# Split the X tile's loads and stores into three channel parts with per-part store semaphores, and move the layer-1 statistics matmul one pair earlier

A Trainium2 kernel in raw Bass, reviewed for correctness before it was run.

## The reference

~~~python
import numpy as np
import jax
import jax.numpy as jnp
def _softmax(x, axis=-1):
    return jax.nn.softmax(x, axis=axis)
def _gelu(x):
    return jax.nn.gelu(x, approximate=True)
def _silu(x):
    return jax.nn.silu(x)
def _sigmoid(x):
    return jax.nn.sigmoid(x)
def _layernorm(x, axis=-1, eps=1e-5):
    m = jnp.mean(x, axis=axis, keepdims=True)
    v = jnp.var(x, axis=axis, keepdims=True)
    return (x - m) / jnp.sqrt(v + eps)
def _scatter_add(tgt, idx, src, axis=0):
    return tgt.at[idx].add(src)
def _segment_sum(src, seg, n):
    return jax.ops.segment_sum(src, seg, n)
kernel_name = 'mk_conv_preact_d2_conv_nchw384_e41d68'
def setup_inputs(seed: int = 0):
    np.random.seed(seed)
    _w = jnp.asarray
    def _rec_inputs():
        import jax
        import jax.numpy as jnp
        _gk = jax.random.key(seed)
        x = -0.0001476 + 0.9999 * jax.random.normal(jax.random.fold_in(_gk, 1), (32, 384, 56, 56), jnp.float32)
        return x
    x = _rec_inputs()
    def _L0_conv_setup():
        import jax, jax.numpy as jnp
        import numpy as np
        from jax import lax
        B, C, H, W = (32, 384, 56, 56)
        key = jax.random.key(seed)
        k1, k2, k3, k4 = jax.random.split(key, 4)
        x = jax.random.normal(k1, (B, C, H, W), dtype=jnp.float32)
        pe = 0.02 * jax.random.normal(k2, (1, C, H, 1), dtype=jnp.float32)
        fan_in = H
        bound = 1.0 / np.sqrt(fan_in)
        weight = jax.random.uniform(k3, (C, 1, H, 1), dtype=jnp.float32, minval=-bound, maxval=bound)
        bias = jax.random.uniform(k4, (C,), dtype=jnp.float32, minval=-bound, maxval=bound)
        return {'x': x, 'pe': pe, 'weight': weight, 'bias': bias}
    _L0_conv_all = _L0_conv_setup()
    _L0_conv_in = {k: v for k, v in _L0_conv_all.items() if k in ('pe', 'weight', 'bias', )}
    del _L0_conv_all
    def _L1_conv_setup():
        import jax, jax.numpy as jnp
        import numpy as np
        from jax import lax
        C = 384
        key = jax.random.key(seed)
        k1, k2 = jax.random.split(key)
        x = jax.random.normal(k1, (16, C, 128, 128), dtype=jnp.float32)
        k = jax.random.normal(k2, (C, 1, 3, 3), dtype=jnp.float32)
        return {'x': x, 'k': k}
    _L1_conv_all = _L1_conv_setup()
    _L1_conv_in = {k: v for k, v in _L1_conv_all.items() if k in ('k', )}
    del _L1_conv_all
    return {
        "x": x,
        "L0_conv_pe": _L0_conv_in["pe"],
        "L0_conv_weight": _L0_conv_in["weight"],
        "L0_conv_bias": _L0_conv_in["bias"],
        "L1_conv_k": _L1_conv_in["k"],
    }
def reference(x, L0_conv_pe, L0_conv_weight, L0_conv_bias, L1_conv_k):
    import jax
    import jax.numpy as jnp
    def _L0_conv_ref(x, pe, weight, bias):
        import jax, jax.numpy as jnp
        import numpy as np
        from jax import lax
        B, C, H, W = (32, 384, 56, 56)
        xp = x + pe
        x_cat = jnp.concatenate([xp, xp[:, :, :H - 1, :]], axis=2)
        out = lax.conv_general_dilated(x_cat, weight, window_strides=(1, 1), padding='VALID', dimension_numbers=('NCHW', 'OIHW', 'NCHW'), feature_group_count=C)
        return out + bias[None, :, None, None]
    def _L1_conv_ref(x, k):
        import jax, jax.numpy as jnp
        import numpy as np
        from jax import lax
        C = 384
        return lax.conv_general_dilated(x, k, window_strides=(1, 1), padding=((1, 1), (1, 1)), rhs_dilation=(1, 1), dimension_numbers=('NCHW', 'OIHW', 'NCHW'), feature_group_count=C)
    def _gn(v, G=32, eps=1e-5):
        B_, C_, H_, W_ = v.shape
        g = v.reshape(B_, G, C_ // G, H_, W_)
        m = jnp.mean(g, axis=(2, 3, 4), keepdims=True)
        s = jnp.var(g, axis=(2, 3, 4), keepdims=True)
        return ((g - m) / jnp.sqrt(s + eps)).reshape(v.shape)
    def _ln_c(v, eps=1e-6):
        m = jnp.mean(v, axis=1, keepdims=True)
        s = jnp.var(v, axis=1, keepdims=True)
        return (v - m) / jnp.sqrt(s + eps)
    def _ln_t(v, eps=1e-5):
        m = jnp.mean(v, axis=-1, keepdims=True)
        s = jnp.var(v, axis=-1, keepdims=True)
        return (v - m) / jnp.sqrt(s + eps)
    def _to_tokens(v):
        B_, C_, H_, W_ = v.shape
        return v.reshape(B_, C_, H_ * W_).transpose(0, 2, 1)
    def _from_tokens(t, like):
        B_, C_, H_, W_ = like.shape
        return t.transpose(0, 2, 1).reshape(B_, C_, H_, W_)
    x = x + _L0_conv_ref(_gn(x), L0_conv_pe, L0_conv_weight, L0_conv_bias)
    x = x + _L1_conv_ref(_gn(x), L1_conv_k)
    return x
_drawn_inputs = setup_inputs
def setup_inputs(seed=0):
    import zlib
    import numpy as np
    out = dict(_drawn_inputs(seed))
    spreads = {}
    factors = {'L0_conv_pe': 5.497}
    for name, (base, spread) in spreads.items():
        noise = np.random.default_rng([zlib.crc32(name.encode()), seed]).standard_normal(out[name].shape)
        drawn = base * np.exp(spread * noise) if base else spread * noise
        out[name] = jnp.asarray(drawn.astype(out[name].dtype))
    for name, factor in factors.items():
        out[name] = (out[name] * factor).astype(out[name].dtype)
    return out
~~~

## The kernel before

This version passed the check below.

~~~python
from contextlib import ExitStack
import concourse.bass as bass
from concourse import mybir
P_ODD = 64
ROWS = 56
KP = P_ODD + ROWS
CG = 12
NB = 16
V = 28
N = NB * V
VP = V + 2
NCH = 384
NGROUP = NCH // CG
HALVES = 2
UNITS = NGROUP * HALVES
BANK = 512
EPS = 1e-5
PAIRS = CG // 2
NX = 4
ACT_IMAGES = 8
W_DMAS = 5
F32 = mybir.dt.float32
ALU = mybir.AluOpType
ACT = mybir.ActivationFunctionType
def residual_convs(nc, x_h, t0_h, bias_h, t1_h, pe_h, out_h):
    with ExitStack() as ctx:
        def sb(name, shape):
            return ctx.enter_context(nc.sbuf_tensor(name, shape, F32))
        def ps(name, shape):
            return ctx.enter_context(nc.psum_tensor(name, shape, F32))
        def sem(name):
            return ctx.enter_context(nc.semaphore(name))
        X = [sb(f"X{k}", [128, CG, NB, V]) for k in range(NX)]
        XN0 = sb("XN0", [128, CG, N + 1])
        XN1 = [sb(f"XN1_{k}", [128, CG, NB, VP]) for k in range(2)]
        W0 = [sb(f"W0_{k}", [128, CG, KP]) for k in range(2)]
        W1 = [sb(f"W1_{k}", [128, CG, 4, P_ODD]) for k in range(2)]
        PE = sb("PE", [128, NCH])
        ST = [[sb(f"ST{l}_{k}", [128, NB, 6]) for k in range(2)] for l in range(2)]
        SUM = [sb(f"SUM{l}", [128, NB, 6]) for l in range(2)]
        TMP = [sb(f"TMP{l}", [128, NB, 3]) for l in range(2)]
        MSQ = [sb(f"MSQ{l}", [128, NB]) for l in range(2)]
        VAR = [sb(f"VAR{l}", [128, NB]) for l in range(2)]
        SCALE = [sb(f"SCALE{l}", [128, 2, NB]) for l in range(2)]
        SHIFT = [sb(f"SHIFT{l}", [128, 2, NB]) for l in range(2)]
        AVG = sb("AVG", [128, KP])
        SKIP = ctx.enter_context(nc.sbuf_tensor("SKIP", [128, ACT_IMAGES, 2, CG, V], mybir.dt.bfloat16))
        POWER = sb("POWER", [128, NB])
        conv0 = [ps(f"conv0_{k}", [128, BANK]) for k in range(3)]
        conv1 = [ps(f"conv1_{k}", [128, 2, BANK]) for k in range(2)]
        sums = ps("sums", [128, 2, NB * 6])
        x_loaded = [sem(f"x_loaded{k}") for k in range(NX)]
        x_stored = [sem(f"x_stored{k}") for k in range(NX)]
        w_loaded = [sem(f"w_loaded{k}") for k in range(2)]
        pe_loaded = sem("pe_loaded")
        x_cleared = [sem(f"x_cleared{k}") for k in range(NX)]
        w_cleared = [sem(f"w_cleared{k}") for k in range(2)]
        xn1_cleared = sem("xn1_cleared")
        st0_cleared = sem("st0_cleared")
        pe_filled = sem("pe_filled")
        avg_filled = sem("avg_filled")
        power_filled = sem("power_filled")
        stats_done = [sem(f"stats{l}_done") for l in range(2)]
        squares_done = [sem(f"squares{l}_done") for l in range(2)]
        sums_done = [sem(f"sums{l}_done") for l in range(2)]
        sums_copied = [sem(f"sums{l}_copied") for l in range(2)]
        norm_step = [sem(f"norm{l}_step") for l in range(2)]
        pool_passed = sem("pool_passed")
        norm_ready = [sem(f"norm{l}_ready") for l in range(2)]
        xn_ready = [sem(f"xn{l}_ready") for l in range(2)]
        conv0_done = sem("conv0_done")
        x1_done = sem("x1_done")
        conv1_done = sem("conv1_done")
        x2_done = sem("x2_done")
        block = ctx.enter_context(nc.Block())
        def after(u, n):
            return (u[0] + (u[1] + n) // NX, (u[1] + n) % NX)
        def count(u, each=1, more=0):
            return u[0] * (NX * each) + (u[1] * each + more)
        def slots(eng, slot):
            slot((-1, 3))
            slot((0, 0))
            with eng.Fori(0, (UNITS - NX) // NX) as m:
                for r in range(1, NX + 1):
                    slot((m + r // NX, r % NX), body=True)
            for r in range(1, NX):
                slot((UNITS // NX - 1, r))
        def known(u, body):
            return UNITS // 2 if body else NX * u[0] + u[1]
        def exists(u, n, body):
            return 0 <= known(u, body) + n < UNITS
        @block.sync
        def _(sp):
            def load_x(u):
                k = u[1]
                row = x_h[count(u)]
                sp.dma_start(X[k][0:ROWS].rearrange("p c b v -> p (c b v)"), row[0]).then_inc(x_loaded[k], 16)
                sp.dma_start(X[k][P_ODD:KP].rearrange("p c b v -> p (c b v)"), row[1]).then_inc(x_loaded[k], 16)
            def load_w(g, j):
                done = w_loaded[j]
                sp.dma_start(W0[j][0:ROWS, :, 0:ROWS], t0_h[g]).then_inc(done, 16)
                sp.dma_start(W0[j][P_ODD:KP, :, P_ODD:KP], t0_h[g]).then_inc(done, 16)
                sp.dma_start(W0[j][ROWS:ROWS + 1, :, :], bias_h[g]).then_inc(done, 16)
                sp.dma_start(W1[j][0:ROWS, :, 1:4, :].rearrange("p c s i -> p c (s i)"),
                             t1_h[g][:, :, 0:3, :].rearrange("p c s i -> p c (s i)")).then_inc(done, 16)
                sp.dma_start(W1[j][P_ODD:KP, :, 0:3, :].rearrange("p c s i -> p c (s i)"),
                             t1_h[g][:, :, 1:4, :].rearrange("p c s i -> p c (s i)")).then_inc(done, 16)
            def store(u):
                k = u[1]
                sp.wait_ge(x2_done, count(u, PAIRS, PAIRS))
                row = out_h[count(u)]
                sp.dma_start(row[0], X[k][0:ROWS].rearrange("p c b v -> p (c b v)")).then_inc(x_stored[k], 16)
                sp.dma_start(row[1], X[k][P_ODD:KP].rearrange("p c b v -> p (c b v)")).then_inc(x_stored[k], 16)
            def store_and_reload(u):
                store(u)
                if u[1] % 2:
                    load_w(u[0] * 2 + (u[1] // 2 + 2), u[1] // 2)
                sp.wait_ge(x_stored[u[1]], 32 * u[0] + 32)
                load_x(after(u, NX))
            sp.wait_ge(x_cleared[0], 2)
            load_x((0, 0))
            sp.wait_ge(pe_filled, 1)
            sp.dma_start(PE[0:ROWS, :], pe_h).then_inc(pe_loaded, 16)
            sp.dma_start(PE[P_ODD:KP, :], pe_h).then_inc(pe_loaded, 16)
            sp.wait_ge(w_cleared[0], 2)
            load_w(0, 0)
            for k in range(1, NX):
                sp.wait_ge(x_cleared[k], 1)
                load_x((0, k))
                if k == 1:
                    sp.wait_ge(w_cleared[1], 2)
                    load_w(1, 1)
            with sp.Fori(0, UNITS // NX - 1) as m:
                for r in range(NX):
                    store_and_reload((m, r))
            for r in range(NX):
                store((UNITS // NX - 1, r))
            for k in range(NX):
                sp.wait_ge(x_stored[k], 32 * (UNITS // NX))
        @block.vector
        def _(dve):
            nc.vector.memset(X[0][:, 0:PAIRS], 0.0).then_inc(x_cleared[0], 1)
            for k in range(2):
                nc.vector.memset(W0[k][:], 0.0).then_inc(w_cleared[k], 1)
                nc.vector.memset(W1[k][:], 0.0).then_inc(w_cleared[k], 1)
            def statistics(l, u, body, images):
                for b in images:
                    if b == (0 if l else ACT_IMAGES):
                        if l == 0:
                            dve.wait_ge(x_loaded[u[1]], 32 * u[0] + 32)
                        else:
                            dve.wait_ge(x1_done, count(u, CG, CG))
                        if known(u, body) >= 2:
                            dve.wait_ge(sums_done[l], count(u, 1, -1))
                    last = nc.vector.bn_stats(ST[l][u[1] % 2][0:KP, b, :], X[u[1]][0:KP, :, b, :])
                    if b == NB - 1:
                        last.then_inc(stats_done[l], 1)
            def add_conv0(u, c):
                bank = conv0[c % 3]
                dve.wait_ge(conv0_done, count(u, CG, c + 1))
                x = X[u[1]][0:KP, c].rearrange("p b v -> p (b v)")
                nc.vector.scalar_tensor_tensor(out=x, in0=bank[0:KP, 0:N], scalar=bank[0:KP, N:N + 1], in1=x,
                                               op0=ALU.add, op1=ALU.add).then_inc(x1_done, 1)
            def add_conv1(u, j):
                dve.wait_ge(conv1_done, count(u, PAIRS, j + 1))
                x = X[u[1]][0:KP, 2 * j:2 * j + 2].rearrange("p c b v -> p c (b v)")
                nc.vector.tensor_tensor(x, conv1[j % 2][0:KP, :, 0:N], x, ALU.add).then_inc(x2_done, 1)
            def slot(u, body=False):
                if exists(u, 1, body):
                    for c in range(CG):
                        add_conv0(after(u, 1), c)
                for j in range(PAIRS):
                    if j < 3 and exists(u, 1, body):
                        statistics(1, after(u, 1), body, range(NB * j // 3, NB * (j + 1) // 3))
                    if j >= 3 and exists(u, 3, body):
                        n = NB - ACT_IMAGES
                        statistics(0, after(u, 3), body,
                                   range(ACT_IMAGES + n * (j - 3) // 3, ACT_IMAGES + n * (j - 2) // 3))
                    if exists(u, 0, body):
                        add_conv1(u, j)
            dve.wait_ge(st0_cleared, 2)
            for k in range(2):
                statistics(0, (0, k), False, range(ACT_IMAGES, NB))
                if k == 0:
                    nc.vector.memset(X[2][:], 0.0).then_inc(x_cleared[2], 1)
            slots(dve, slot)
        def sum_statistics(pe, l, u, body):
            pe.wait_ge(squares_done[l], count(u, 1, 1))
            if l == 0 and known(u, body) == 1:
                pe.wait_ge(sums_copied[0], 1)
            elif l == 0 and known(u, body) >= 2:
                pe.wait_ge(sums_copied[1], count(u, 1, -1))
            elif l == 1 and exists(u, 1, body):
                pe.wait_ge(sums_copied[0], count(u, 1, 2))
            elif l == 1:
                pe.wait_ge(sums_copied[1], count(u))
            nc.tensor.matmul(sums[0:KP, l, :], AVG[0:KP, :],
                             ST[l][u[1] % 2][0:KP].rearrange("p b s -> p (b s)"),
                             start=True, stop=True).then_inc(sums_done[l], 1)
        @block.tensor
        def _(pe):
            def layer0(u, body, c):
                g = (u[1] // 2) % 2
                if c == 0:
                    pe.wait_ge(xn_ready[0], count(u, 1, 1))
                    pe.wait_ge(w_loaded[g], 16 * W_DMAS * u[0] + 16 * W_DMAS)
                if known(u, body) * CG + c >= 3:
                    pe.wait_ge(x1_done, count(u, CG, c - 2))
                nc.tensor.matmul(conv0[c % 3][0:KP, 0:N + 1], W0[g][0:KP, c, :], XN0[0:KP, c, :],
                                 start=True, stop=True).then_inc(conv0_done, 1)
            def layer1(u, body, j):
                g = (u[1] // 2) % 2
                if j == 0:
                    pe.wait_ge(xn_ready[1], count(u, 1, 1))
                if known(u, body) * PAIRS + j >= 2:
                    pe.wait_ge(x2_done, count(u, PAIRS, j - 1))
                for i in range(2):
                    c = 2 * j + i
                    even = conv1[j % 2][0:P_ODD, i, 0:N]
                    odd = conv1[j % 2][P_ODD:KP, i, 0:N]
                    for part in range(2):
                        for out, side in ((even, 0), (odd, 1)):
                            last = nc.tensor.matmul(out, W1[g][0:KP, c, 2 * side + part, 0:out.shape[0]],
                                                    XN1[u[1] % 2][0:KP, c, :, side + part:side + part + V],
                                                    start=part == 0, stop=part == 1)
                last.then_inc(conv1_done, 1)
            def slot(u, body=False):
                if exists(u, 1, body):
                    for c in range(CG):
                        layer0(after(u, 1), body, c)
                        if c == 3 and exists(u, 2, body):
                            sum_statistics(pe, 0, after(u, 2), body)
                for j in range(PAIRS):
                    if exists(u, 0, body):
                        layer1(u, body, j)
                    if j == 3 and exists(u, 1, body):
                        sum_statistics(pe, 1, after(u, 1), body)
            pe.wait_ge(avg_filled, 3)
            sum_statistics(pe, 0, (0, 0), False)
            pe.wait_ge(xn1_cleared, 2)
            pe.wait_ge(pe_loaded, 32)
            slots(pe, slot)
        @block.scalar
        def _(act):
            def squares(l, u):
                first = ACT_IMAGES if l == 0 else 0
                st = ST[l][u[1] % 2][0:KP, first:].rearrange("p b (a s) -> p b a s", a=2)
                act.wait_ge(stats_done[l], count(u, 1, 1))
                nc.scalar.activation(st[:, :, :, 0], st[:, :, :, 1], ACT.Square,
                                     scale=float(CG * V / 2) ** 0.5).then_inc(squares_done[l], 1)
            def statistics0(u, body, images):
                for b in images:
                    if b == 0:
                        act.wait_ge(x_loaded[u[1]], 32 * u[0] + 32)
                        if known(u, body) >= 2:
                            act.wait_ge(sums_done[0], count(u, 1, -1))
                        if known(u, body) >= 1:
                            act.wait_ge(squares_done[0], count(u))
                    x = X[u[1]][0:KP, :, b, :]
                    st = ST[0][u[1] % 2]
                    nc.scalar.activation(SKIP[0:KP, b, 0], x, ACT.Square, accum_out=st[0:KP, b, 0:1])
                    nc.scalar.activation(SKIP[0:KP, b, 1], x, ACT.Copy, scale=2.0 / (CG * V),
                                         accum_out=st[0:KP, b, 1:2])
            def copy_sums(l, u, body):
                act.wait_ge(sums_done[l], count(u, 1, 1))
                if known(u, body) >= 1:
                    act.wait_ge(norm_ready[l], count(u))
                nc.scalar.activation(SUM[l][0:KP].rearrange("p b s -> p (b s)"), sums[0:KP, l, :],
                                     ACT.Copy).then_inc(sums_copied[l], 1)
            def normalise(u, body, images):
                for b in images:
                    if b == 0:
                        act.wait_ge(norm_ready[1], count(u, 1, 1))
                        if known(u, body) >= 2:
                            act.wait_ge(conv1_done, count(u, PAIRS, -PAIRS))
                    last = nc.scalar.activation(XN1[u[1] % 2][0:KP, :, b, 1:1 + V], X[u[1]][0:KP, :, b, :],
                                                ACT.Identity, bias=SHIFT[1][0:KP, u[1] % 2, b:b + 1],
                                                scale=SCALE[1][0:KP, u[1] % 2, b:b + 1])
                    if b == NB - 1:
                        last.then_inc(xn_ready[1], 1)
            def slot(u, body=False):
                if exists(u, 3, body):
                    statistics0(after(u, 3), body, range(ACT_IMAGES))
                if exists(u, 1, body):
                    squares(1, after(u, 1))
                    copy_sums(1, after(u, 1), body)
                    normalise(after(u, 1), body, range(8))
                if exists(u, 3, body):
                    squares(0, after(u, 3))
                if exists(u, 1, body):
                    normalise(after(u, 1), body, range(8, 14))
                if exists(u, 3, body):
                    copy_sums(0, after(u, 3), body)
                if exists(u, 1, body):
                    normalise(after(u, 1), body, range(14, NB))
            act.wait_ge(st0_cleared, 2)
            for k in range(2):
                statistics0((0, k), False, range(ACT_IMAGES))
                if k == 1:
                    act.wait_ge(xn1_cleared, 2)
                squares(0, (0, k))
                copy_sums(0, (0, k), False)
            slots(act, slot)
        @block.gpsimd
        def _(pool):
            nc.gpsimd.memset(X[0][:, PAIRS:CG], 0.0).then_inc(x_cleared[0], 1)
            nc.gpsimd.memset(AVG[:, 0:ROWS], -1.0 / (2 * 2 * ROWS)).then_inc(avg_filled, 1)
            nc.gpsimd.memset(AVG[:, ROWS:P_ODD], 0.0).then_inc(avg_filled, 1)
            nc.gpsimd.memset(AVG[:, P_ODD:KP], -1.0 / (2 * 2 * ROWS)).then_inc(avg_filled, 1)
            nc.gpsimd.memset(PE[:], 1.0).then_inc(pe_filled, 1)
            nc.gpsimd.memset(POWER[:], -0.5).then_inc(power_filled, 1)
            for k in range(2):
                nc.gpsimd.memset(ST[0][k][:], 0.0).then_inc(st0_cleared, 1)
            nc.gpsimd.memset(X[1][:], 0.0).then_inc(x_cleared[1], 1)
            for k in range(2):
                nc.gpsimd.memset(XN1[k][:, :, :, 0:VP:VP - 1], 0.0).then_inc(xn1_cleared, 1)
            nc.gpsimd.memset(X[3][:], 0.0).then_inc(x_cleared[3], 1)
            pool.wait_ge(power_filled, 1)
            pool.wait_ge(pe_loaded, 32)
            STEPS = 7
            def wait_alone(sem, value):
                pool.wait_ge(sem, value)
                pool.sem_inc(pool_passed, 1)
            def scale_and_shift(l, u, body):
                steps = [0]
                def step(instruction):
                    instruction.then_inc(norm_step[l], 1)
                    steps[0] += 1
                    wait_alone(norm_step[l], count(u, STEPS, steps[0]))
                pool.wait_ge(sums_copied[l], count(u, 1, 1))
                if l == 1 and known(u, body) >= 2:
                    pool.wait_ge(xn_ready[1], count(u, 1, -1))
                s, t = SUM[l][0:KP], TMP[l][0:KP]
                msq, var = MSQ[l][0:KP], VAR[l][0:KP]
                scale, shift = SCALE[l][0:KP, u[1] % 2], SHIFT[l][0:KP, u[1] % 2]
                step(nc.gpsimd.tensor_tensor(t, s[:, :, 0:3], s[:, :, 3:6], ALU.add))
                step(nc.gpsimd.tensor_tensor(var, t[:, :, 0], t[:, :, 2], ALU.add))
                step(nc.gpsimd.tensor_tensor(msq, t[:, :, 1], t[:, :, 1], ALU.mult))
                step(nc.gpsimd.tensor_scalar(var, var, -2.0 / (CG * V), EPS, ALU.mult, ALU.add))
                step(nc.gpsimd.tensor_tensor(var, var, msq, ALU.subtract))
                step(nc.gpsimd.tensor_scalar(var, var, EPS, 1.0, ALU.max, ALU.mult))
                step(nc.gpsimd.tensor_tensor(scale, var, POWER[0:KP], ALU.pow))
                nc.gpsimd.tensor_tensor(shift, t[:, :, 1], scale, ALU.mult).then_inc(norm_ready[l], 1)
            def normalise(u, body):
                if known(u, body) >= 1:
                    wait_alone(conv0_done, count(u, CG))
                wait_alone(norm_ready[0], count(u, 1, 1))
                for b in range(NB):
                    nc.gpsimd.tensor_scalar(XN0[0:KP, :, b * V:(b + 1) * V], X[u[1]][0:KP, :, b, :],
                                                   SCALE[0][0:KP, u[1] % 2, b:b + 1],
                                                   SHIFT[0][0:KP, u[1] % 2, b:b + 1], ALU.mult, ALU.add)
                pe = PE[0:KP, bass.ds(CG * (u[0] * 2 + u[1] // 2), CG)]
                nc.gpsimd.tensor_copy(XN0[0:KP, :, N], pe).then_inc(xn_ready[0], 1)
            def slot(u, body=False):
                if exists(u, 2, body):
                    normalise(after(u, 2), body)
                if exists(u, 1, body):
                    scale_and_shift(1, after(u, 1), body)
                if exists(u, 3, body):
                    scale_and_shift(0, after(u, 3), body)
            scale_and_shift(0, (0, 0), False)
            normalise((0, 0), False)
            scale_and_shift(0, (0, 1), False)
            slots(pool, slot)
def kernel(x, L0_conv_pe, L0_conv_weight, L0_conv_bias, L1_conv_k):
    import numpy as np
    import concourse.bacc as bacc
    from concourse import mybir as my
    from concourse.bass_utils import run_bass_kernel_spmd
    x = np.asarray(x)
    pe, w, bias, k = (np.asarray(a) for a in (L0_conv_pe, L0_conv_weight, L0_conv_bias, L1_conv_k))
    B, C, H, W = x.shape
    x_rows = x.reshape(HALVES, NB, NGROUP, CG, H, V, 2).transpose(2, 0, 6, 4, 3, 1, 5)
    x_rows = np.ascontiguousarray(x_rows).reshape(UNITS, 2, H, CG * NB * V)
    i = np.arange(H)
    taps = w.reshape(C, H)
    t0 = taps[:, (i[:, None] - i[None, :]) % H].reshape(NGROUP, CG, H, H).transpose(0, 2, 1, 3)
    t0 = np.ascontiguousarray(t0)
    bias_rows = np.zeros((NGROUP, 1, CG, KP), bias.dtype)
    bias_rows[..., 0:H] = bias_rows[..., P_ODD:KP] = bias.reshape(NGROUP, 1, CG, 1)
    k3 = k.reshape(C, 3, 3)
    band = np.zeros((4, C, H, P_ODD), k.dtype)
    for s, dx in enumerate((1, 0, 2, 1)):
        for dy in range(3):
            h = i[(i - dy + 1 >= 0) & (i - dy + 1 < H)]
            band[s][:, h, h - dy + 1] = k3[:, dy, dx][:, None]
    t1 = np.ascontiguousarray(band.reshape(4, NGROUP, CG, H, P_ODD).transpose(1, 3, 2, 0, 4))
    pe_rows = np.ascontiguousarray(pe.reshape(C, H).T)
    nc = bacc.Bacc("TRN2", target_bir_lowering=False, num_devices=1)
    arrays, args = {}, []
    for name, a in (("x", x_rows), ("t0", t0), ("bias", bias_rows), ("t1", t1), ("pe", pe_rows)):
        arrays[name] = a
        args.append(nc.dram_tensor(name, a.shape, my.dt.from_np(a.dtype), kind="ExternalInput").ap())
    out = nc.dram_tensor("out", x_rows.shape, my.dt.from_np(x_rows.dtype), kind="ExternalOutput").ap()
    residual_convs(nc, *args, out)
    r = run_bass_kernel_spmd(nc, [arrays], core_ids=[0])
    y = r.results[0]["out"].reshape(NGROUP, HALVES, 2, H, CG, NB, V).transpose(1, 5, 0, 4, 3, 6, 2)
    return np.ascontiguousarray(y).reshape(B, C, H, W)
~~~

## The change

The change shortens the turnaround of each X buffer. A unit's twelve channels are stored and reloaded in three parts of four, so the first part can leave and be refilled while VectorE is still adding the second convolution to later channels. Each buffer and part gets its own store semaphore, and the load semaphore now counts six DMAs per unit. The layer-1 statistics matmul is issued after pair 2 instead of pair 3, so that normalisation of the next unit can start sooner.

~~~diff
--- before.py
+++ after.py
@@ -16,8 +16,10 @@
 BANK = 512
 EPS = 1e-5
 PAIRS = CG // 2
 NX = 4
+PARTS = 3
+CP = CG // PARTS
 ACT_IMAGES = 8
 W_DMAS = 5
 F32 = mybir.dt.float32
 ALU = mybir.AluOpType
@@ -49,9 +51,9 @@
         conv0 = [ps(f"conv0_{k}", [128, BANK]) for k in range(3)]
         conv1 = [ps(f"conv1_{k}", [128, 2, BANK]) for k in range(2)]
         sums = ps("sums", [128, 2, NB * 6])
         x_loaded = [sem(f"x_loaded{k}") for k in range(NX)]
-        x_stored = [sem(f"x_stored{k}") for k in range(NX)]
+        x_stored = [[sem(f"x_stored{k}_{p}") for p in range(PARTS)] for k in range(NX)]
         w_loaded = [sem(f"w_loaded{k}") for k in range(2)]
         pe_loaded = sem("pe_loaded")
         x_cleared = [sem(f"x_cleared{k}") for k in range(NX)]
         w_cleared = [sem(f"w_cleared{k}") for k in range(2)]
@@ -90,13 +92,28 @@
         def exists(u, n, body):
             return 0 <= known(u, body) + n < UNITS
         @block.sync
         def _(sp):
-            def load_x(u):
+            def load_x(u, parts=range(PARTS)):
                 k = u[1]
                 row = x_h[count(u)]
-                sp.dma_start(X[k][0:ROWS].rearrange("p c b v -> p (c b v)"), row[0]).then_inc(x_loaded[k], 16)
-                sp.dma_start(X[k][P_ODD:KP].rearrange("p c b v -> p (c b v)"), row[1]).then_inc(x_loaded[k], 16)
+                for p in parts:
+                    here = slice(p * CP, (p + 1) * CP)
+                    for side, at in ((0, 0), (1, P_ODD)):
+                        sp.dma_start(X[k][at:at + ROWS, here].rearrange("p c b v -> p (c b v)"),
+                                     row[side, :, p * CP * N:(p + 1) * CP * N]).then_inc(x_loaded[k], 16)
+            def store(u, p):
+                k = u[1]
+                row = out_h[count(u)]
+                here = slice(p * CP, (p + 1) * CP)
+                sp.wait_ge(x2_done, count(u, PAIRS, (p + 1) * CP // 2))
+                for side, at in ((0, 0), (1, P_ODD)):
+                    sp.dma_start(row[side, :, p * CP * N:(p + 1) * CP * N],
+                                 X[k][at:at + ROWS, here].rearrange("p c b v -> p (c b v)"),
+                                 ).then_inc(x_stored[k][p], 16)
+            def reload(u, p):
+                sp.wait_ge(x_stored[u[1]][p], 32 * u[0] + 32)
+                load_x(after(u, NX), (p,))
             def load_w(g, j):
                 done = w_loaded[j]
                 sp.dma_start(W0[j][0:ROWS, :, 0:ROWS], t0_h[g]).then_inc(done, 16)
                 sp.dma_start(W0[j][P_ODD:KP, :, P_ODD:KP], t0_h[g]).then_inc(done, 16)
@@ -104,20 +121,16 @@
                 sp.dma_start(W1[j][0:ROWS, :, 1:4, :].rearrange("p c s i -> p c (s i)"),
                              t1_h[g][:, :, 0:3, :].rearrange("p c s i -> p c (s i)")).then_inc(done, 16)
                 sp.dma_start(W1[j][P_ODD:KP, :, 0:3, :].rearrange("p c s i -> p c (s i)"),
                              t1_h[g][:, :, 1:4, :].rearrange("p c s i -> p c (s i)")).then_inc(done, 16)
-            def store(u):
-                k = u[1]
-                sp.wait_ge(x2_done, count(u, PAIRS, PAIRS))
-                row = out_h[count(u)]
-                sp.dma_start(row[0], X[k][0:ROWS].rearrange("p c b v -> p (c b v)")).then_inc(x_stored[k], 16)
-                sp.dma_start(row[1], X[k][P_ODD:KP].rearrange("p c b v -> p (c b v)")).then_inc(x_stored[k], 16)
             def store_and_reload(u):
-                store(u)
+                for p in range(PARTS):
+                    store(u, p)
+                    if p > 0:
+                        reload(u, p - 1)
+                reload(u, PARTS - 1)
                 if u[1] % 2:
                     load_w(u[0] * 2 + (u[1] // 2 + 2), u[1] // 2)
-                sp.wait_ge(x_stored[u[1]], 32 * u[0] + 32)
-                load_x(after(u, NX))
             sp.wait_ge(x_cleared[0], 2)
             load_x((0, 0))
             sp.wait_ge(pe_filled, 1)
             sp.dma_start(PE[0:ROWS, :], pe_h).then_inc(pe_loaded, 16)
@@ -133,11 +146,13 @@
             with sp.Fori(0, UNITS // NX - 1) as m:
                 for r in range(NX):
                     store_and_reload((m, r))
             for r in range(NX):
-                store((UNITS // NX - 1, r))
+                for p in range(PARTS):
+                    store((UNITS // NX - 1, r), p)
             for k in range(NX):
-                sp.wait_ge(x_stored[k], 32 * (UNITS // NX))
+                for p in range(PARTS):
+                    sp.wait_ge(x_stored[k][p], 32 * (UNITS // NX))
         @block.vector
         def _(dve):
             nc.vector.memset(X[0][:, 0:PAIRS], 0.0).then_inc(x_cleared[0], 1)
             for k in range(2):
@@ -146,9 +161,9 @@
             def statistics(l, u, body, images):
                 for b in images:
                     if b == (0 if l else ACT_IMAGES):
                         if l == 0:
-                            dve.wait_ge(x_loaded[u[1]], 32 * u[0] + 32)
+                            dve.wait_ge(x_loaded[u[1]], 32 * PARTS * u[0] + 32 * PARTS)
                         else:
                             dve.wait_ge(x1_done, count(u, CG, CG))
                         if known(u, body) >= 2:
                             dve.wait_ge(sums_done[l], count(u, 1, -1))
@@ -232,9 +247,9 @@
                             sum_statistics(pe, 0, after(u, 2), body)
                 for j in range(PAIRS):
                     if exists(u, 0, body):
                         layer1(u, body, j)
-                    if j == 3 and exists(u, 1, body):
+                    if j == 2 and exists(u, 1, body):
                         sum_statistics(pe, 1, after(u, 1), body)
             pe.wait_ge(avg_filled, 3)
             sum_statistics(pe, 0, (0, 0), False)
             pe.wait_ge(xn1_cleared, 2)
@@ -250,9 +265,9 @@
                                      scale=float(CG * V / 2) ** 0.5).then_inc(squares_done[l], 1)
             def statistics0(u, body, images):
                 for b in images:
                     if b == 0:
-                        act.wait_ge(x_loaded[u[1]], 32 * u[0] + 32)
+                        act.wait_ge(x_loaded[u[1]], 32 * PARTS * u[0] + 32 * PARTS)
                         if known(u, body) >= 2:
                             act.wait_ge(sums_done[0], count(u, 1, -1))
                         if known(u, body) >= 1:
                             act.wait_ge(squares_done[0], count(u))
~~~

## The check

The check is the build for the chip, then a run in the instruction-level simulator with its race detector on. The run must end, and the outputs must be finite and agree with the reference within bounds. The ways it can end:

A. it passes
B. a data race: two accesses to the same memory (SBUF, PSUM or DRAM) that nothing orders, a PSUM bank conflict among them
C. a semaphore race: a wait that different increments can meet, or an increment or clear that is not ordered with a wait and can change what the wait sees
D. deadlock or hang: instructions wait on each other for ever, whether the build finds the cycle, the simulator stops, or the run times out
E. NaN or inf turns up in an output or on the way
F. wrong values: finite, but they differ from the reference by more than the check allows
G. a read of memory that was never written or still holds another tile's data, or an access out of bounds
H. the build refuses the kernel: no space, an operand or instruction that the hardware rules do not allow, or a check of the builder such as low-precision accumulation
I. the chip stops the program with an error

## The review, before the run

**Part store against VectorE's adds.** Part p holds channels 4p to 4p+3, which are pairs 2p and 2p+1. `sp.wait_ge(x2_done, count(u, PAIRS, (p + 1) * CP // 2))` asks for 6u+2, 6u+4 and 6u+6, exactly the adds that write the part. Adds still running write other channels, so bytes are disjoint.

**Part reload against the store and older readers.** `reload` waits `x_stored[u[1]][p]` for `32 * u[0] + 32`, which is both 16-count stores of that part on this lap. No other part can fill that count, because each part has its own semaphore.

The other readers of X[k] for unit u, apart from VectorE's adds, are both statistics passes, Pool's `normalise` and ScalarE's `normalise`. All finish before `xn_ready[1]`, which `layer1` awaits at j == 0. Even x2_done = 6u+2 therefore follows every one of them. After `add_conv1(u, 1)`, VectorE reads only X of units u+1 and u+3 in that slot.

**`x_loaded` counts.** A load is 3 parts × 2 sides × 16 = 96. Both waits became `32 * PARTS * u[0] + 32 * PARTS`, which is 96 per lap, so a partial load cannot meet them. Early parts of the next lap raise the semaphore only after the previous lap's waits on VectorE and ScalarE have passed, through the x2_done chain. The largest value is 1536; `w_loaded` already reached 1280.

**Gap rows 56..63.** The DMAs do not write them, but `add_conv1` does, for all channels. The next lap's ScalarE reader needs x_loaded to include part 2, and that load is issued after SP saw x2_done = 6u+6. The ordering survives the split.

**`load_w`.** It now follows the last reload. `store(u, 2)` has already waited for all six pairs of an odd unit, so PE has finished with W0[j] and W1[j]. The later issue depends only on SP's own DMAs, so it adds no cycle.

**PE statistics matmul at j == 2.** This place deserves the least trust, because PE blocks there.
- `sum_statistics(1, u+1)` needs squares of u+1, hence VectorE's image 15.
- The image ranges are 0–4, 5–9 and 10–15. Image 15 is issued at VectorE's j == 2, before `add_conv1(u, 2)`, so it needs only conv1 pairs 0 and 1. PE has already issued both.
- `layer1(u, 2)` needs x2_done = 6u+1, which is `add_conv1(u, 0)`.
- ScalarE reaches `squares(1, u+1)` after `statistics0(u+3)`, which needs the reload after unit u−1, complete once VectorE's slot u−1 is done.
- The wait `sums_copied[0] >= u+3` refers to the copy of unit u+2. Its matmul was issued earlier in the same PE slot, at c == 3, and its ScalarE copy is in slot u−1.

No cycle appears. In the first slot PE makes no `layer1` call, and the wait is for two copies, both from ScalarE's prologue.

**`sums` bank.** Both layers share one bank, as the Trainium skill's PSUM page says must be guarded by bank. The layer-1 matmul still waits for all earlier layer-0 copies, and the next layer-0 matmul waits for `sums_copied[1]`. The move keeps this alternation. The last unit's branch, `sums_copied[1] >= 63`, is unaffected.

**XN1, SCALE, SHIFT, SUM and ST.** Their reuse is guarded by explicit waits on conv1_done, xn_ready, norm_ready and sums_done, none of which relied on the j == 3 position.

**Shapes and tail.** Each DMA moves [56, 1792] on both sides. The channel slice is contiguous within a partition, and the three column ranges cover 5376. Fifteen loop laps plus the tail give 16 × 32 = 512 on each of the twelve store semaphores, matching the final waits. About 49 semaphores are used out of the 256 on the core, of which some are reserved. PSUM still uses eight banks, and SBUF is unchanged.

**Numerics.** No arithmetic changed.

Chances: A 91%, B 2%, C 2%, D 2%, E 0.5%, F 0.5%, G 0.5%, H 1%, I 0.5%.

Forecast: A

## The result

The version passed the check.

## Why

The version passed, with the race detector on. The orderings below are read from the code. Each slip named here was not run.

**Reload against the store of the same bytes.** SP issues `store(u, 0)`, `store(u, 1)`, `reload(u, 0)`, `store(u, 2)`, `reload(u, 1)`, `reload(u, 2)`. When SP reaches the wait in `reload(u, 0)`, four store DMAs of the unit may be in flight. `sp.wait_ge(x_stored[u[1]][p], 32 * u[0] + 32)` counts only the two of its own part, because each buffer and part has its own semaphore. With one semaphore per buffer and a wait for the first 32 of the lap, increments of part 1's stores could have met part 0's wait. The reload could then have been issued before its part's store had finished.

**Store against VectorE's adds.** The thresholds of `sp.wait_ge(x2_done, count(u, PAIRS, (p + 1) * CP // 2))` are 6u+2, 6u+4 and 6u+6. The pairs below each threshold are exactly the writers of that part and of the earlier ones. With `p * CP // 2`, part 0 would have waited for 6u, which the previous unit's adds already supply.

**Full loads.** Six DMAs add 96 per lap, and both readers wait for `32 * PARTS * u[0] + 32 * PARTS`. A wait left at the old formula would have passed its first lap on 32 of 96, with channels still arriving. Part 0 of the next lap cannot raise the count too soon. Its issue needs add 6u+2, which lies behind both readers' waits for unit u.

**Gap rows 56 to 63.** No DMA on X touches them; `add_conv1` rewrites them for every channel. The next reader needs all 96 counts, and the last two DMAs are issued after SP has seen 6u+6. The full count therefore orders these rows too.

**Weights.** `load_w` now follows the last reload, so `store(u, 2)` has already waited for all six pairs. Placed straight after `store(u, 0)`, it could have overwritten `W1` while pairs 2 to 5 were still to be computed.

**The statistics matmul at `j == 2`.** PE's order in a slot is `layer1` pairs 0, 1 and 2, then `sum_statistics(1, u+1)`. VectorE's order is images 0–4, add 0, images 5–9, add 1, images 10–15, add 2. PE's wait on `squares_done[1]` needs image 15, which lies behind adds 0 and 1. Those need conv1 pairs 0 and 1, already issued, so this path closes no cycle. ScalarE's `squares(1, u+1)` also stands behind `statistics0(u+3)`, which needs only the reload after unit u−1 and earlier layer-0 work.

At `j == 1` the same argument still holds. At `j == 0`, PE's wait would stand ahead of `layer1` pair 1, while VectorE's image 15 stands behind add 1, which waits for that pair. PE would wait for VectorE and VectorE for PE.

**The shared `sums` bank.** The layer-1 matmul waits for `sums_copied[0]` of unit u+2, and the next layer-0 matmul waits for `sums_copied[1]` of unit u+1. The matmul moved within one slot after the `c == 3` call, so this alternation is unchanged.

**What the evidence does not settle.** One passing result does not show which of these orderings was ever close to its limit. It also gives no time, so whether the split shortens the turnaround is open.

## On a chip

Nothing shown ran on a chip, so real DMA timing and any gain in speed stay open. The Trainium skill's page "DMA: Bandwidth & Descriptors" says that only the full count proves that data has landed, and that DMAs sharing a semaphore can fill each other's counts. By the code, the changed waits on DMA semaphores ask for the full 32 or 96 of each lap, and no later lap's DMA on the same semaphore is issued before the waits that need the earlier count have passed.

## The review in hindsight

The forecast was right. Two steps decided it. The first was tying every `x_stored` wait to a single part: "No other part can fill that count, because each part has its own semaphore." The second was walking PE and VectorE in code order around `j == 2`, down to which image range holds image 15 and which adds stand before it. The review also followed the gap rows that no DMA writes, where an ordering could have been lost by splitting the load.

One sentence is loose. "After `add_conv1(u, 1)`, VectorE reads only X of units u+1 and u+3 in that slot" leaves out adds 2 to 5, which still read unit u's X. The earlier remark that adds still running write other channels, with disjoint bytes, covers those reads too, so the conclusion stands.

The review called the `j == 2` wait the least trusted place but did not measure its margin. By the code order, and not by a run, position 1 would also be free of a cycle and position 0 would hang.

## What to carry to other kernels

When one transfer is cut into parts, give each part that is waited for separately its own completion semaphore, and raise the wait of every reader of the whole to the new total. Check too that no later DMA on a semaphore is issued before the waits for the earlier count have passed, unless its issuer is already ordered behind that full count. The Trainium skill's DMA page warns that two DMAs in flight on one semaphore can fill each other's counts.
Check rows that no DMA writes as well, since their order may rest only on the full count.
When a blocking wait moves earlier in one engine's stream, list what that engine has issued by then, and confirm that the awaited work needs nothing issued later.
